# Second-choice scatter split in two, bias adds moved behind the scatters, earlier z matmuls on PE, and a finer final combine and store

A Trainium2 kernel in raw Bass, reviewed for correctness before it was run.

## The reference

~~~python
import numpy as np
import jax
import jax.numpy as jnp
def _softmax(x, axis=-1):
    return jax.nn.softmax(x, axis=axis)
def _gelu(x):
    return jax.nn.gelu(x, approximate=True)
def _silu(x):
    return jax.nn.silu(x)
def _sigmoid(x):
    return jax.nn.sigmoid(x)
def _layernorm(x, axis=-1, eps=1e-05):
    m = jnp.mean(x, axis=axis, keepdims=True)
    v = jnp.var(x, axis=axis, keepdims=True)
    return (x - m) / jnp.sqrt(v + eps)
def _scatter_add(tgt, idx, src, axis=0):
    return tgt.at[idx].add(src)
def _segment_sum(src, seg, n):
    return jax.ops.segment_sum(src, seg, n)
kernel_name = 'mk_prb_d1_jaxref_r8_edb984'
def setup_inputs(seed: int=0):
    np.random.seed(seed)
    _w = jnp.asarray
    def _L0_attn_setup():
        import jax, jax.numpy as jnp
        import numpy as np
        DIM = 128
        NUM_HEADS = 16
        HEAD_DIM = DIM // NUM_HEADS
        NB_FEATURES = 32
        def _kernel_feature_map(x, proj):
            z = jnp.einsum('bhtd,hdf->bhtf', x, proj)
            return jnp.exp(z - jnp.max(z, axis=-1, keepdims=True))
        key = jax.random.key(seed)
        k1, k2, k3, k4, k5 = jax.random.split(key, 5)
        x = jax.random.normal(k1, (4, 512, DIM), dtype=jnp.float32)
        w_qkv = jax.random.normal(k2, (DIM, 3 * DIM), dtype=jnp.float32) / np.sqrt(DIM)
        w_out = jax.random.normal(k3, (DIM, DIM), dtype=jnp.float32) / np.sqrt(DIM)
        b_out = jnp.zeros((DIM,), dtype=jnp.float32)
        proj = 0.05 * jax.random.normal(k4, (NUM_HEADS, HEAD_DIM, NB_FEATURES), dtype=jnp.float32)
        return {'x': x, 'w_qkv': w_qkv, 'w_out': w_out, 'b_out': b_out, 'proj': proj}
    _L0_attn_in = _L0_attn_setup()
    def _L0_ffn_setup():
        import jax, jax.numpy as jnp
        import numpy as np
        B, T, D, E, FF, K = (4, 128, 128, 8, 256, 2)
        SINKHORN_ITERS = 3
        def _sinkhorn(log_alpha, iters=SINKHORN_ITERS):
            for _ in range(iters):
                log_alpha = log_alpha - jax.nn.logsumexp(log_alpha, axis=-1, keepdims=True)
                log_alpha = log_alpha - jax.nn.logsumexp(log_alpha, axis=-2, keepdims=True)
            gates = jnp.exp(log_alpha)
            return gates / (jnp.sum(gates, axis=-1, keepdims=True) + 1e-08)
        key = jax.random.key(seed)
        ks = jax.random.split(key, 7)
        scale = 0.02
        return {'x': jax.random.normal(ks[0], (B, T, D), dtype=jnp.float32), 'router_w': jax.random.normal(ks[1], (E, D), dtype=jnp.float32) * scale, 'router_b': jnp.zeros((E,), dtype=jnp.float32), 'temperature': jnp.ones((1,), dtype=jnp.float32) * 0.5, 'wg': jax.random.normal(ks[2], (E, D, FF), dtype=jnp.float32) * scale, 'wp': jax.random.normal(ks[3], (E, D, FF), dtype=jnp.float32) * scale, 'wo': jax.random.normal(ks[4], (E, FF, D), dtype=jnp.float32) * scale}
    _L0_ffn_in = _L0_ffn_setup()
    _d = {'L0_attn_x': _L0_attn_in['x'], 'L0_attn_w_qkv': _L0_attn_in['w_qkv'], 'L0_attn_w_out': _L0_attn_in['w_out'], 'L0_attn_b_out': _L0_attn_in['b_out'], 'L0_attn_proj': _L0_attn_in['proj'], 'L0_ffn_router_w': _L0_ffn_in['router_w'], 'L0_ffn_router_b': _L0_ffn_in['router_b'], 'L0_ffn_temperature': _L0_ffn_in['temperature'], 'L0_ffn_wg': _L0_ffn_in['wg'], 'L0_ffn_wp': _L0_ffn_in['wp'], 'L0_ffn_wo': _L0_ffn_in['wo']}
    _x0 = _d['L0_attn_x']
    _d['L0_attn_x'] = jax.random.normal(jax.random.fold_in(jax.random.key(seed), 1), (16, 256, 128), dtype=_x0.dtype)
    del _x0
    return _d
def reference(L0_attn_x, L0_attn_w_qkv, L0_attn_w_out, L0_attn_b_out, L0_attn_proj, L0_ffn_router_w, L0_ffn_router_b, L0_ffn_temperature, L0_ffn_wg, L0_ffn_wp, L0_ffn_wo):
    def _L0_attn_ref(x, w_qkv, w_out, b_out, proj):
        import jax, jax.numpy as jnp
        import numpy as np
        DIM = 128
        NUM_HEADS = 16
        HEAD_DIM = DIM // NUM_HEADS
        NB_FEATURES = 32
        def _kernel_feature_map(x, proj):
            z = jnp.einsum('bhtd,hdf->bhtf', x, proj)
            return jnp.exp(z - jnp.max(z, axis=-1, keepdims=True))
        B, T, _ = x.shape
        qkv = x @ w_qkv
        q, k, v = jnp.split(qkv, 3, axis=-1)
        def to_heads(t):
            return t.reshape(B, T, NUM_HEADS, HEAD_DIM).transpose(0, 2, 1, 3)
        q, k, v = (to_heads(q), to_heads(k), to_heads(v))
        q_prime = _kernel_feature_map(q, proj)
        k_prime = _kernel_feature_map(k, proj)
        kv = jnp.einsum('bhtf,bhtd->bhfd', k_prime, v)
        k_sum = jnp.sum(k_prime, axis=2)
        z = 1.0 / (jnp.einsum('bhtf,bhf->bht', q_prime, k_sum) + 1e-06)
        out = jnp.einsum('bhtf,bhfd,bht->bhtd', q_prime, kv, z)
        out = out.transpose(0, 2, 1, 3).reshape(B, T, DIM)
        return out @ w_out + b_out
    def _L0_ffn_ref(x, router_w, router_b, temperature, wg, wp, wo):
        import jax, jax.numpy as jnp
        import numpy as np
        B, T, D, E, FF, K = (4, 128, 128, 8, 256, 2)
        SINKHORN_ITERS = 3
        def _sinkhorn(log_alpha, iters=SINKHORN_ITERS):
            for _ in range(iters):
                log_alpha = log_alpha - jax.nn.logsumexp(log_alpha, axis=-1, keepdims=True)
                log_alpha = log_alpha - jax.nn.logsumexp(log_alpha, axis=-2, keepdims=True)
            gates = jnp.exp(log_alpha)
            return gates / (jnp.sum(gates, axis=-1, keepdims=True) + 1e-08)
        temp = jnp.maximum(temperature, 0.1)
        scores = (jnp.einsum('btd,ed->bte', x, router_w) + router_b) / temp
        gates = _sinkhorn(scores)
        topk_vals, topk_idx = jax.lax.top_k(gates, K)
        topk_gates = topk_vals / (jnp.sum(topk_vals, axis=-1, keepdims=True) + 1e-08)
        g = jax.nn.relu(jnp.einsum('btd,edf->btef', x, wg))
        p = jnp.einsum('btd,edf->btef', x, wp)
        all_out = jnp.einsum('btef,efd->bted', g * p, wo)
        gathered = jnp.take_along_axis(all_out, topk_idx[..., None], axis=2)
        expert_out = jnp.sum(gathered * topk_gates[..., None], axis=2)
        return x + expert_out
    x = L0_attn_x
    xn = _layernorm(x, axis=-1)
    x = x + _L0_attn_ref(xn, L0_attn_w_qkv, L0_attn_w_out, L0_attn_b_out, L0_attn_proj) + _L0_ffn_ref(xn, L0_ffn_router_w, L0_ffn_router_b, L0_ffn_temperature, L0_ffn_wg, L0_ffn_wp, L0_ffn_wo)
    return x
_drawn_inputs = setup_inputs
def setup_inputs(seed=0):
    import zlib
    import numpy as np
    out = dict(_drawn_inputs(seed))
    spreads = {'L0_attn_b_out': (0.0, 0.465), 'L0_ffn_router_b': (0.0, 0.8)}
    factors = {'L0_attn_proj': 64.0,
     'L0_ffn_router_w': 8.0,
     'L0_ffn_wg': 8.0,
     'L0_ffn_wp': 8.0,
     'L0_ffn_wo': 8.0,
     'L0_attn_w_qkv': 4.113,
     'L0_attn_w_out': 4.08}
    for name, (base, spread) in spreads.items():
        noise = np.random.default_rng([zlib.crc32(name.encode()), seed]).standard_normal(out[name].shape)
        drawn = base * np.exp(spread * noise) if base else spread * noise
        out[name] = jnp.asarray(drawn.astype(out[name].dtype))
    for name, factor in factors.items():
        out[name] = (out[name] * factor).astype(out[name].dtype)
    return out
~~~

## The kernel before

This version passed the check below.

Parts that the change does not touch are left out, as marked.

~~~python
from contextlib import ExitStack
import concourse.bass as bass
from concourse import mybir
F32 = mybir.dt.float32
F32R = mybir.dt.float32r
I32 = mybir.dt.int32
ALU = mybir.AluOpType
ACT = mybir.ActivationFunctionType
AX_X = mybir.AxisListType.X
P = 128
LN_EPS = 1e-5
DEN_EPS = 1e-6
GATE_EPS = 1e-8
SINKHORN_ITERS = 3
SQRT_TABLE = "sqrt_and_others"
EXP_LN_TABLE = "natural_log_exp_and_others"
def build_program(nc, x, wqT, wkT, wv, w_out, b_out, proj, router_wT, router_b, temperature, w_expert, out):
    D = wv.shape[0]
    NT = x.shape[1] // D
    NB = NT // 2
    HEADS, F = 16, proj.shape[1]
    HD = D // HEADS
    E = router_wT.shape[1]
    FF = w_expert.shape[2] // 3
    FC = FF // P
    FEAT = HEADS * F
    CH = FEAT // P
    HC = HEADS // CH
    VC = HC * HD
    AUG = VC + HC
    TOPK = 2
    ST = 256
    SLOT_TILES = (NT * P * TOPK - E) // ST + E
    LOOP = 6
    GROUP = 4
    NG = NT // GROUP
    BY_ACT = 2
    LOOP_FROM = 2
    LINKS = 8
    EARLY = 14
    FLIGHT = 4
    PER_TWO = 10
    LEAD = 1
    YR = 16
    DX = D + 16
    USED = D + 2
    SPARE = SLOT_TILES * ST
    TOKENS = NT * P
    slots_x = nc.dram_tensor("slots_x", [SLOT_TILES * ST, DX], F32, kind="Internal").ap()
    rows_y = nc.dram_tensor("rows_y", [SLOT_TILES * ST + TOPK * TOKENS, D], F32, kind="Internal").ap()
    with ExitStack() as ctx:
        def sb(name, shape, dt=F32):
            return ctx.enter_context(nc.sbuf_tensor(name, shape, dt))
        def sem(name):
            return ctx.enter_context(nc.semaphore(name))
        ident = sb("ident", [P, P])
        ones = sb("ones", [P, P])
# ... lines 58 to 66 left out
        gap = sb("gap", [P, 2 * SLOT_TILES])
        acc = sb("acc", [P, NT, D])
        xn = sb("xn", [P, NT, DX])
        v_aug = sb("v_aug", [P, NT, CH * AUG])
        wqT_sb, wkT_sb, wv_sb, w_out_sb = (sb(n, [P, D]) for n in ("wqT_sb", "wkT_sb", "wv_sb", "w_out_sb"))
# ... lines 72 to 95 left out
        W = NT * E
# ... lines 97 to 128 left out
        bank = [ctx.enter_context(nc.psum_tensor(f"bank{i}", [P, 512], F32)) for i in range(8)]
        V_BANK, Z_BANK, QT_BANK, KV_BANK, ROUTE_BANK = 0, 1, 5, 6, 7
        ND = CH * AUG
# ... lines 132 to 173 left out
        N_FEATURE_WEIGHTS, N_WEIGHTS = 3, 5
# ... lines 175 to 212 left out
        def y_plane(k, g):
            whole = (xn, w_tile)[k][:, :, :].rearrange("p j d -> p (j d)")
            return whole[:, g * GROUP * D:(g + 1) * GROUP * D]
        def in_token_order(t, col):
            return t[:, :, col].rearrange("p (n two) -> p two n", two=2)
        def in_routing_order(t):
            return t[:, :].rearrange("p (two n) -> p two n", two=2)
        def store_group(engine, g, added, before):
            engine.wait_ge(added, TOPK * (before + 1))
            cols = slice(g * GROUP * D, (g + 1) * GROUP * D)
            engine.dma_start(out[:, cols], acc[:, g * GROUP:(g + 1) * GROUP, :].rearrange("p j d -> p (j d)"))\
                .then_inc(out_stored, 16)
        def combine(engine, k, g, added, before):
            engine.wait_ge(plane_landed[k][g], 16)
            if k == 1:
                engine.wait_ge(added, TOPK * before + 1)
            tiles = acc[:, g * GROUP:(g + 1) * GROUP, :].rearrange("p j d -> p (j d)")
            engine.tensor_tensor(tiles, y_plane(k, g), tiles, ALU.add).then_inc(added, 1)
# ... lines 231 to 243 left out
        def _(sp):
            for g in range(NG):
                cols = slice(g * GROUP * D, (g + 1) * GROUP * D)
                sp.dma_start(acc[:, g * GROUP:(g + 1) * GROUP, :].rearrange("p j d -> p (j d)"),
                             x[:, cols]).then_inc(x_landed[g], 16)
            for dst, src in ((wv_sb[:, :], wv), (w_out_sb[:, :], w_out), (b_out_sb[:, :], b_out.broadcast_to([P, D])),
                             (router_b_sb[:, :], router_b.broadcast_to([P, E])),
                             (temp_sb[:, :], temperature.broadcast_to([P, 1]))):
                sp.dma_start(dst, src).then_inc(weights_landed, 16)
            sp.wait_ge(zeros_set, 1)
            ZR = ST * SLOT_TILES // P
            for r in range(0, ZR, 2):
                rows = slots_x.rearrange("(p r) d -> p (r d)", p=P)
                sp.dma_start(rows[:, r * DX:(r + 2) * DX], zeros).then_inc(zeros_landed, 16)
            expert_reg = sp.alloc_register("expert_reg")
            xs = slots_x.rearrange("(k t p) d -> k p t d", t=2, p=P)
            def load_rows(k, q, r):
                if late(k, LOOP):
                    sp.wait_ge(y_copied, k - LOOP + 1)
                sp.dma_start(x_tile[r][:, :, :],
                             xs[bass.ds(k, 1), :, :, 0:USED].rearrange("a p t d -> (a p) t d"))\
                    .then_inc(rows_landed[r], 16)
            def load_weights(k, q, r):
                sp.reg_load(expert_reg, expert_i[0:1, bass.ds(k, 1)])
                e = bass.ds(sp.snap(expert_reg, min_val=0, max_val=E - 1), 1)
                if late(k, LOOP):
                    sp.wait_ge(y_ready, k - LOOP + 1)
                sp.dma_start(w_tile[:, r, :], w_expert[e, :, :].rearrange("a p n -> (a p) n"))\
                    .then_inc(w_landed[r], 16)
            def expert_step(q, r):
                weights, rows = ahead(LOOP - 1, q, r), ahead(4, q, r)
                if exists(weights[0]) and late(weights[0], LOOP):
                    load_weights(*weights)
                if exists(rows[0]):
                    load_rows(*rows)
            sp.wait_ge(zeros_landed, 16 * (ST * SLOT_TILES // P // 2))
            sp.wait_ge(experts_ready, 1)
            for k in range(LOOP):
                load_weights(*ahead(k, 0, 0))
            for i in range(FLIGHT):
                sp.wait_ge(scattered[i], 16 * NT * TOPK // FLIGHT)
            for k in range(4):
                load_rows(*ahead(k, 0, 0))
            experts(sp, expert_step)
            for n in range(YR):
                r = (SLOT_TILES + n) % YR
                sp.wait_ge(y_sent[r], 2 * 16 * len(range(r, SLOT_TILES, YR)))
            planes = rows_y[SPARE:SPARE + TOPK * TOKENS, :].rearrange("(k p j) d -> k p (j d)", k=TOPK, p=P)
            for n in range(NG // 2):
                for g in (n, NG // 2 + n):
                    for k in range(TOPK):
                        sp.dma_start(y_plane(k, g), planes[k, :, g * GROUP * D:(g + 1) * GROUP * D])\
                            .then_inc(plane_landed[k][g], 16)
            for g in range(NG // 2):
                store_group(sp, g, added_by_pool, g)
            sp.wait_ge(out_stored, 16 * NG)
        @block.gpsimd
        def _(pool):
            def row_after(k):
                pool.iota(xn[:, :, D], pattern=[[1, NT]], base=SPARE + k * TOKENS, channel_multiplier=NT,
                          allow_small_or_imprecise_dtypes=True).then_inc(meta_set, 1)
            pool.memset(head_of_row[:, :], 1.0).then_inc(head_set, 1)
            pool.memset(eps_tile[:, :], LN_EPS).then_inc(consts_set, 1)
            pool.memset(ones[:, :], 1.0).then_inc(consts_set, 1)
            pool.wait_ge(head_set, 1)
            pool.affine_select(out=head_of_row[:, :], in_=head_of_row[:, :], compare_op=ALU.is_ge, fill=0.0, base=0,
                               pattern=[[-HD, HEADS]], channel_multiplier=1).then_inc(head_set, 1)
            pool.memset(zeros, 0.0).then_inc(zeros_set, 1)
            pool.wait_ge(head_set, 2)
            pool.affine_select(out=head_of_row[:, :], in_=head_of_row[:, :], compare_op=ALU.is_ge, fill=0.0,
                               base=HD - 1, pattern=[[HD, HEADS]], channel_multiplier=-1).then_inc(head_set, 1)
            pool.memset(ident[:, :], 0.0).then_inc(zeros_set, 1)
            pool.memset(xn[:, :, D:DX], 0.0).then_inc(zeros_set, 1)
            pool.memset(earlier[:, :], 1.0).then_inc(zeros_set, 1)
            pool.memset(scan_keep[:, :, :], 1.0).then_inc(zeros_set, 1)
            pool.wait_ge(zeros_set, 5)
            pool.affine_select(out=ident[:, :], in_=ident[:, :], compare_op=ALU.not_equal, fill=1.0, base=0,
                               pattern=[[-1, P]], channel_multiplier=1).then_inc(ident_set, 1)
            pool.affine_select(out=earlier[:, :], in_=earlier[:, :], compare_op=ALU.is_ge, fill=0.0, base=-1,
                               pattern=[[1, P]], channel_multiplier=-1).then_inc(consts_set, 1)
            pool.wait_ge(consts_set, 3)
            pool.tensor_copy(earlier_r[:, :], earlier[:, :]).then_inc(consts_set, 1)
            pool.tensor_copy(ones_r[:, :], ones[:, :]).then_inc(consts_set, 1)
            row_after(0)
            pool.iota(spare_row[:, :], pattern=[[P, 2 * SLOT_TILES]], base=0, channel_multiplier=1,
                      allow_small_or_imprecise_dtypes=True).then_inc(consts_set, 1)
            pool.memset(scan_keep[:, :, 0:1], 0.0).then_inc(consts_set, 1)
            pool.iota(rank_of_expert[:, :], pattern=[[-1, E]], base=E, channel_multiplier=0,
                      allow_small_or_imprecise_dtypes=True).then_inc(consts_set, 1)
            pool.iota(tile_number[:, :, :], pattern=[[ST, SLOT_TILES], [0, E]], base=0, channel_multiplier=0,
                      allow_small_or_imprecise_dtypes=True).then_inc(consts_set, 1)
            for g in range(NG):
                pool.wait_ge(rstd_done, g + 1)
                for t in range(GROUP - BY_ACT):
                    j = g * GROUP + t
                    ins = pool.tensor_scalar(xn[:, j, 0:D], acc[:, j, :], moments[:, j, 0:1], rstd[:, j:j + 1],
                                             ALU.subtract, ALU.mult)
                ins.then_inc(xn_by_pool, 1)
            for g in range(NG):
                cols = slice(g * GROUP * P, (g + 1) * GROUP * P)
                pool.wait_ge(xnT_copied, g + 1)
                pool.tensor_copy(by_token_tile(xnT_high[:, cols]), xnT_group(g)).then_inc(xnT_rounded, 1)
# ... lines 346 to 351 left out
                pool.wait_ge(xnT_split, g + 1)
                pool.memset(v_group(g)[:, :, VC:AUG], 1.0).then_inc(ones_set, 1)
            def half_tile(n):
                return n // 2, slice(n % 2 * D // 2, (n % 2 + 1) * D // 2)
            def add_xn(n):
                j, cols = half_tile(n)
                pool.tensor_tensor(acc[:, j, cols], acc[:, j, cols], xn[:, j, cols], ALU.add).then_inc(base_added, 1)
            def add_bias(g):
                tiles = acc[:, g * GROUP:(g + 1) * GROUP, :]
                pool.tensor_tensor(tiles, tiles, over_tiles(b_out_sb, GROUP), ALU.add).then_inc(bias_added, 1)
            pool.wait_ge(weights_landed, 16 * N_WEIGHTS)
            pool.wait_ge(xn_by_pool, NG)
            pool.wait_ge(xn_by_act, NG)
            for g in range(NG - 2):
                set_ones(g)
                add_bias(g)
            pool.wait_ge(gates_exped, 1)
            parts = by_tile(gate_exp)
            for n in range(3):
                half, to = E >> (n + 1), (gate_half, gate_quarter, gate_sum)[n]
                if n >= 1:
                    pool.wait_ge(gates_summed, n)
                to = to[:, :].rearrange("p (i e) -> p i e", e=half)
                pool.tensor_tensor(to, parts[:, :, 0:half], parts[:, :, half:2 * half], ALU.add).then_inc(gates_summed, 1)
                parts = to
            pool.wait_ge(gates_summed, 3)
            pool.tensor_scalar(gate_sum[:, :], gate_sum[:, :], GATE_EPS, None, ALU.add).then_inc(gates_summed, 1)
            for g in range(NG - 2, NG):
                set_ones(g)
            pool.wait_ge(zeros_landed, 16 * (ST * SLOT_TILES // P // 2))
            pool.wait_ge(weights_set, TOPK)
            for k in range(TOPK):
                pool.wait_ge(slots_ready, k + 1)
                pool.wait_ge(bias_added, NG - 2)
                if k == 1:
                    pool.wait_ge(base_added, NT)
                    for i in range(FLIGHT):
                        pool.wait_ge(scattered[i], 16 * NT // FLIGHT)
                    for g in range(NG - 2, NG):
                        add_bias(g)
                    row_after(1)
                    pool.tensor_copy(in_token_order(xn, D + 1), in_routing_order(second_weight)).then_inc(meta_set, 1)
                    pool.wait_ge(meta_set, 3)
                for j in range(NT):
                    i = routing_tile(j)
                    n = k * NT + j
                    if n >= FLIGHT:
                        pool.wait_ge(scattered[n % FLIGHT], 16 * (n // FLIGHT))
                    pool.wait_ge(z_shifted, 4 * LOOP_FROM - LEAD + 8 * n // PER_TWO)
                    pool.indirect_dma_start(slots_x, bass.IndirectOffsetOnAxis(slot_i[k][:, i:i + 1], 0),
                                            xn[:, j, :], None).then_inc(scattered[n % FLIGHT], 16)
                    add_xn(n)
            def send_rows(k):
                pool.wait_ge(y_copied, k + 1)
                for t in range(2):
                    pool.indirect_dma_start(rows_y, bass.IndirectOffsetOnAxis(row_i[:, k, t:t + 1], 0), y_tile(k, t), None)\
                        .then_inc(y_sent[k % YR], 16)
                    pool.memset(gap[:, 2 * k + t:2 * k + t + 1], 0.0)
            pool.wait_ge(acc_added, EARLY - 1)
            for k in range(SLOT_TILES):
                send_rows(k)
            pool.wait_ge(acc_added, GROUP // 2 * (NG // 2))
            for n in range(NG // 2):
                for k in range(TOPK):
                    combine(pool, k, n, added_by_pool, n)
        CONSTS = 9
        @block.tensor
        def _(pe):
            def feature_weights():
                pe.wait_ge(diag_ready, 1)
                diag = proj_diag[:, :, :].rearrange("p h f -> p (h f)")
                pe.matmul(bank[2][:, :], wkT_sb[:, :], diag, start=True, stop=True).then_inc(w_feat_ready, 1)
                pe.matmul(bank[3][:, :], wqT_sb[:, :], diag, start=True, stop=True).then_inc(w_feat_ready, 1)
            def keep_warm(n, free_bank):
                for _ in range(n):
                    pe.matmul(bank[free_bank][:, 0:P], ones[:, :], ones[:, :], start=True, stop=True)
            def transposes(g):
                if g >= 2:
# ... lines 430 to 432 left out
                for t in range(GROUP):
                    mm = pe.transpose(bank[g % 2][:, t * P:(t + 1) * P], xn[:, g * GROUP + t, 0:D], ident[:, :])
                mm.then_inc(xnT_ready, 1)
            def router(g):
                pe.wait_ge(xnT_copied, g + 1)
                for t in range(GROUP):
                    j = g * GROUP + t
                    i = routing_tile(j)
                    mm = pe.matmul(bank[ROUTE_BANK][:, i * E:(i + 1) * E], xnT(j),
                                   router_sb[:, :], start=True, stop=True)
                mm.then_inc(scores_ready, 1)
            pe.wait_ge(consts_set, 2)
# ... lines 445 to 455 left out
            def z(n, f):
# ... lines 457 to 460 left out
                to, half, qk = bank[Z_BANK + n][:, :], n % 2, n // 2
                pe.matmul(to, xT(xnT_high, f, half), w_feat_high[:, qk, :], start=True, stop=False)
                pe.matmul(to, xT(xnT_high, f, half), w_feat_low[:, qk, :], start=False, stop=False)
                pe.matmul(to, xT(xnT_low, f, half), w_feat_high[:, qk, :], start=False, stop=True).then_inc(z_ready, 1)
            def values(g):
                if g == 0:
# ... lines 467 to 472 left out
            def kv(b, par):
                pe.wait_ge(feat_ready, 4 * b + 2)
                pe.wait_ge(v_copied, NG - 1 if b == 0 else NG)
                pe.wait_ge(ones_set, b // 2 + 1)
                if late(b, 1):
# ... lines 478 to 485 left out
            def qT(h, b, par, route):
# ... lines 487 to 489 left out
                elif h == 1:
                    pe.wait_ge(slots_ready, TOPK)
                    pe.wait_ge(qT_copied, 2 * b)
                elif late(b, 2):
                    pe.wait_ge(acc_added, b - 1)
                for c in range(CH):
                    mm = pe.transpose(bank[qT_bank(h, route)][:, c * P:(c + 1) * P],
                                      feat[par][2 + h][:, c * P:(c + 1) * P], ident[:, :])
                mm.then_inc(qT_ready, 1)
            def numden(b, par):
                pe.wait_ge(qT_copied, 2 * b + 2)
                pe.wait_ge(kv_masked, b + 1)
                for h in range(2):
                    for c in range(CH):
                        at = ND + (h * CH + c) * AUG
                        mm = pe.matmul(bank[KV_BANK][:, at:at + AUG], qT_sb[h][:, c * P:(c + 1) * P],
                                       kv_sb[par][:, c, :], start=True, stop=True)
                mm.then_inc(nd_ready, 1)
            def attention_T(b):
# ... lines 509 to 513 left out
            def project(b, last, route):
                pe.wait_ge(attT_copied, b + 1)
                if not last:
                    pe.wait_ge(qT_copied, 2 * b + (4 if route else 3))
                for h in range(2):
                    mm = pe.matmul(bank[QT_BANK][:, h * P:(h + 1) * P], attT[:, h * P:(h + 1) * P],
                                   w_out_sb[:, :], start=True, stop=True)
                mm.then_inc(proj_ready, 1)
            def route_link(n):
                part = n % 5
                if n < 0:
                    router(NG - 1)
                elif n >= 5 * SINKHORN_ITERS:
                    if n == 5 * SINKHORN_ITERS + 1:
                        pe.wait_ge(mask_ready, 1)
                        pe.matmul(bank[ROUTE_BANK][:, 0:W], earlier_r[:, :], mask[:, :], start=True, stop=True)
                        pe.matmul(bank[ROUTE_BANK][:, W:2 * W], ones_r[:, :], mask[:, :], start=True, stop=True)\
                            .then_inc(counts_ready, 1)
                elif part == 2:
                    values(2 * (n // 5))
                    pe.wait_ge(row_normed, n // 5 + 1)
# ... lines 535 to 537 left out
                    mm.then_inc(cols_in, 1)
                elif part == 4:
                    values(2 * (n // 5) + 1)
                    pe.wait_ge(col_normed, n // 5 + 1)
                    for h in range(2):
                        mm = pe.transpose(bank[ROUTE_BANK][:, W + h * P:W + (h + 1) * P],
                                          col_log[:, h * P:(h + 1) * P], ident[:, :])
                    mm.then_inc(rows_in, 1)
            def step(b, b_half, par, front=True, back=True, tail=True, route=False):
                f, f_par = b + 1, 1 - par
                link = LINKS * f if route else None
                if route and b < 0:
                    route_link(link - 1)
                if front:
                    z(0, f)
                elif back:
                    keep_warm(6, ROUTE_BANK)
                if route and b >= 0:
                    route_link(link - 1)
                if front:
                    z(1, f)
                if route:
                    for n in range(3):
                        route_link(link + n)
                    z(2, f)
                    route_link(link + 3)
                    route_link(link + 4)
                    z(3, f)
                    route_link(link + 5)
                    route_link(link + 6)
                if back:
                    if route:
                        values(NG - 2)
                        values(NG - 1)
                    kv(b, par)
                if tail:
                    attention_T(b - 1)
                if not front and back:
                    keep_warm(3, ROUTE_BANK)
                if back:
                    qT(0, b, par, route)
                if front and not route:
                    z(2, f)
                if back:
                    qT(1, b, par, route)
                if route and back:
                    route_link(link + LINKS)
                if front and not route:
                    z(3, f)
                if tail:
                    project(b - 1, last=not back, route=route)
                if not front and back:
                    keep_warm(3, Z_BANK)
                if back:
                    numden(b, par)
            pe.wait_ge(xnT_copied, NG)
            pe.wait_ge(w_feat_split, 2)
            attend_early(pe, step)
            def rows_T(k, q, r):
                pe.wait_ge(rows_landed[r], 16 * (q + 1))
                if late(k, 2):
                    pe.wait_ge(xT_low_ready, k - 1)
                for t in range(2):
                    mm = pe.transpose(bank[r % 2][:, t * P:(t + 1) * P], x_tile[r][:, t, 0:D], ident[:, :])
                mm.then_inc(xT_ready, 1)
            def up(k, q, r):
# ... lines 604 to 608 left out
                for half in range(2):
                    for c in range(FC):
                        cols = slice(half * FF + c * P, half * FF + (c + 1) * P)
                        to = bank[2 + 2 * half + par][:, c * ST:(c + 1) * ST]
                        pe.matmul(to, w_high[par][:, cols], xT_high[par][:, :], start=True, stop=False)
                        pe.matmul(to, w_high[par][:, cols], xT_low[par][:, :], start=False, stop=False)
                        mm = pe.matmul(to, w_low[par][:, cols], xT_high[par][:, :], start=False, stop=True)
                    mm.then_inc(up_ready, 1)
            def down(k, q, r):
# ... lines 618 to 626 left out
            def expert_step(q, r):
# ... lines 628 to 631 left out
                down(*ahead(0, q, r))
            pe.wait_ge(z_shifted, 4 * (EARLY + 1))
            pe.wait_ge(acc_added, EARLY - 1)
            keep_warm(6, 4)
            rows_T(0, 0, 0)
            rows_T(1, 0, 1)
            keep_warm(4, 4)
            up(0, 0, 0)
            pe.wait_ge(att_ready, EARLY)
            experts(pe, expert_step)
            attend_late(step)
        @block.scalar
        def _(act):
# ... lines 645 to 693 left out
            def route_link(n):
# ... lines 695 to 698 left out
                elif n < 5 * SINKHORN_ITERS:
# ... lines 700 to 706 left out
                    elif part == 3:
# ... lines 708 to 712 left out
                        copy_values(2 * it + 1)
            def step(b, b_half, par, front=True, back=True, tail=True, route=False):
                f, f_par = b + 1, 1 - par
                link = LINKS * f if route else None
# ... lines 717 to 720 left out
                links(0)
                if front:
                    features(0, f, f_par)
                links(1, 2)
                if front:
                    features(1, f, f_par)
                links(3, 4)
                if route:
                    features(2, f, f_par)
                    links(5, 6, 7)
                if back and route:
                    copy_values(NG - 2)
                    copy_values(NG - 1)
# ... lines 734 to 737 left out
                if back:
                    copy_qT(1, b, route)
                if front and not route:
                    features(2, f, f_par)
                if front:
                    features(3, f, f_par)
            def rows_high(k, q, r):
# ... lines 745 to 756 left out
                if late(k, 2):
                    act.wait_ge(hidden_ready, k - 1)
                act.activation(gate_act[r % 2][:, :], bank[2 + r % 2][:, :], ACT.Relu).then_inc(relu_done, 1)
            def expert_step(q, r):
                if exists(ahead(2, q, r)[0]):
                    rows_high(*ahead(2, q, r))
                    weights_high(*ahead(2, q, r))
                if exists(ahead(1, q, r)[0]):
                    relu(*ahead(1, q, r))
            attend_early(act, step, first_weights_high)
            for k in range(2):
                rows_high(k, 0, k)
            relu(0, 0, 0)
            experts(act, expert_step)
            attend_late(step)
            for n in range(NG // 2):
                store_group(act, NG // 2 + n, added_by_dve, n)
        @block.vector
        def _(dve):
            dve.memset(chunk_mask[:, :], 0.0).then_inc(chunk_mask_set, 1)
            dve.wait_ge(chunk_mask_set, 1)
            for m in range(HC):
                rows = slice(F * m, F * (m + 1))
                dve.memset(chunk_mask[rows, HD * m:HD * (m + 1)], 1.0).then_inc(chunk_mask_set, 1)
                dve.memset(chunk_mask[rows, VC + m:VC + m + 1], 1.0).then_inc(chunk_mask_set, 1)
            def statistics(g):
                dve.wait_ge(x_landed[g], 16)
                for t in range(GROUP):
                    ins = dve.bn_stats(stats[:, g * GROUP + t, :], acc[:, g * GROUP + t, :])
                ins.then_inc(stats_done, 1)
                dve.wait_ge(stats_done, g + 1)
                for t in range(GROUP):
                    ins = dve.bn_aggr(moments[:, g * GROUP + t, :], stats[:, g * GROUP + t, :])
                ins.then_inc(moments_done, 1)
            def scale_and_shift(g):
                tiles = slice(g * GROUP, (g + 1) * GROUP)
                dve.wait_ge(std_done, g + 1)
                dve.reciprocal(rstd[:, tiles], std[:, tiles]).then_inc(rstd_done, 1)
# ... lines 795 to 816 left out
            def z_max(n, f):
                dve.wait_ge(z_ready, 4 * f + n + 1)
                dve.tensor_reduce(neg_max[n][:, :], args(n), AX_X, ALU.max, negate=True).then_inc(z_negmax, 1)
            def z_shift(n, f):
                dve.wait_ge(z_negmax, 4 * f + n + 1)
# ... lines 822 to 834 left out
                dve.tensor_scalar(den[:, :, :], nd[:, :, VC:AUG], DEN_EPS, None, ALU.add).then_inc(den_step, 1)
            def invert(b):
                dve.wait_ge(den_step, 2 * b + 1)
                dve.reciprocal(inv_den[:, :, :], den[:, :, :]).then_inc(den_step, 1)
            def divide(b):
                dve.wait_ge(den_step, 2 * b + 2)
                if late(b, 1):
                    dve.wait_ge(attT_ready, b)
                dve.tensor_tensor(att[:, :].rearrange("p (c m d) -> p c m d", c=2 * CH, m=HC),
                                  nd[:, :, 0:VC].rearrange("p c (m d) -> p c m d", m=HC),
                                  inv_den[:, :, :].unsqueeze(3).broadcast_to([P, 2 * CH, HC, HD]), ALU.mult)\
                    .then_inc(att_ready, 1)
            def add_projection(b):
                dve.wait_ge(proj_ready, b + 1)
                dve.wait_ge(base_added, 4 * b + 4)
                if b == GROUP // 2 * (NG - 2):
                    dve.wait_ge(bias_added, NG)
                tiles = acc[:, bass.ds(2 * b, 2), :]
                dve.tensor_tensor(tiles, bank[QT_BANK][:, 0:2 * P].rearrange("p (t d) -> p t d", t=2), tiles, ALU.add)\
                    .then_inc(acc_added, 1)
            own = [0]
            def settle(ins):
                own[0] += 1
                ins.then_inc(route_step, 1)
                dve.wait_ge(route_step, own[0])
            def choose(k, values):
                settle(dve.tensor_reduce(top[k][:, :], by_tile(values), AX_X, ALU.max))
                settle(dve.tensor_tensor(by_tile(is_best), by_tile(values), wide(top[k], E), ALU.is_equal))
                settle(dve.tensor_tensor(by_tile(ranked), by_tile(is_best), over_tiles(rank_of_expert, NT), ALU.mult))
                settle(dve.tensor_reduce(best_rank[:, :], by_tile(ranked), AX_X, ALU.max))
                settle(dve.tensor_tensor(by_tile(chosen[k]), by_tile(ranked), wide(best_rank, E), ALU.is_equal))
            def route_link(n):
                it, part = n // 5, n % 5
                if n < 5 * SINKHORN_ITERS:
                    if part == 0:
                        if it == 0:
                            dve.wait_ge(scores_ready, NG)
# ... lines 872 to 874 left out
                            src = scores[:, :]
                        else:
                            dve.wait_ge(rows_in, it)
                            src = bank[ROUTE_BANK][:, W:2 * W]
                        src = src.rearrange("p (i e) -> p i e", e=E)
                        settle(dve.tensor_reduce(row_max[:, :], src, AX_X, ALU.max))
                        dve.tensor_tensor(by_tile(row_shift), src, wide(row_max, E), ALU.subtract)\
                            .then_inc(row_shifted, 1)
                    elif part == 1:
                        dve.wait_ge(row_exped, it + 1)
                        dve.tensor_reduce(row_sum[:, :], by_tile(row_exp), AX_X, ALU.add).then_inc(row_summed, 1)
                    elif part == 2:
                        dve.wait_ge(row_lned, it + 1)
                        dve.tensor_tensor(by_tile(row_log), by_tile(row_shift), wide(row_ln, E), ALU.subtract)\
                            .then_inc(row_normed, 1)
                    elif part == 3:
                        dve.wait_ge(cols_in, it + 1)
                        dve.tensor_reduce(col_negmax[:, :], bank[ROUTE_BANK][:, 0:W], AX_X, ALU.max, negate=True)\
                            .then_inc(col_maxed, 1)
                    elif part == 4:
                        dve.wait_ge(col_lned, it + 1)
                        dve.tensor_scalar(col_log[:, :], bank[ROUTE_BANK][:, 0:W], col_negmax[:, :], col_ln[:, :],
# ... lines 897 to 907 left out
            def share():
# ... lines 909 to 913 left out
                settle(dve.reciprocal(top_inv[:, :], top_sum[:, :]))
                dve.wait_ge(meta_set, 1)
                dve.tensor_tensor(in_token_order(xn, D + 1), in_routing_order(top[0]), in_routing_order(top_inv), ALU.mult)\
                    .then_inc(weights_set, 1)
                dve.tensor_tensor(second_weight[:, :], top[1][:, :], top_inv[:, :], ALU.mult).then_inc(weights_set, 1)
            def place():
                dve.wait_ge(counts_ready, 1)
# ... lines 921 to 937 left out
                dve.tensor_scalar(expert_i[:, :], expert_f[:, :], float(E - 1), None, ALU.min).then_inc(experts_ready, 1)
            def step(b, b_half, par, front=True, back=True, tail=True, route=False):
                f = b + 1
                link = LINKS * f if route else None
# ... lines 942 to 1030 left out
            attend_early(dve, step, first_weights_low)
            denominators(EARLY - 1)
            invert(EARLY - 1)
            divide(EARLY - 1)
            for k in range(2):
                rows_low(k, 0, k)
            multiply(0, 0, 0)
            dve.wait_ge(base_added, 2 * NT)
            for k in range(SLOT_TILES):
                expert_step(k // LOOP, k % LOOP)
            def combine_group(n):
                dve.wait_ge(acc_added, GROUP // 2 * (NG // 2 + n + 1))
                for k in range(TOPK):
                    combine(dve, k, NG // 2 + n, added_by_dve, n)
            for b in range(EARLY, NB):
                step(b, b // 2, b % 2, front=b + 1 < NB)
            combine_group(0)
            denominators(NB - 1)
            invert(NB - 1)
            divide(NB - 1)
            combine_group(1)
            combine_group(2)
            add_projection(NB - 1)
            combine_group(3)
def kernel(L0_attn_x, L0_attn_w_qkv, L0_attn_w_out, L0_attn_b_out, L0_attn_proj, L0_ffn_router_w, L0_ffn_router_b,
           L0_ffn_temperature, L0_ffn_wg, L0_ffn_wp, L0_ffn_wo):
    import numpy as np
    import concourse.bacc as bacc
    from concourse.bass_utils import run_bass_kernel_spmd
    x = np.asarray(L0_attn_x)
    B, T, D = x.shape
    NT = B * T // P
    w_qkv = np.asarray(L0_attn_w_qkv)
    wg, wp, wo = (np.asarray(a) for a in (L0_ffn_wg, L0_ffn_wp, L0_ffn_wo))
    E, _, FF = wg.shape
    wo_rows = wo.reshape(E, FF // P, P, D).transpose(0, 2, 1, 3).reshape(E, P, FF // P * D)
    arrays = {
        "x_dram": x.reshape(NT, P, D).transpose(1, 0, 2).reshape(P, NT * D),
        "wqT_dram": w_qkv[:, 0:D].T,
# ... lines 1070 to 1081 left out
    args = [nc.dram_tensor(n, a.shape, mybir.dt.from_np(a.dtype), kind="ExternalInput").ap() for n, a in arrays.items()]
    out = nc.dram_tensor("out_dram", (P, NT * D), F32, kind="ExternalOutput").ap()
# ... lines 1084 to 1088 left out
~~~

## The change

The change shortens the serial stretches around routing and at the tail. Pool no longer drains all first-choice scatters before rewriting the row and weight columns of `xn`. It rewrites tiles 0 to 23 first and the last eight later, and adds the output bias only after all scatters, for groups 0 to 5 once the projections of the group are in. PE issues all four z matmuls at the start of a non-route step. At the end, DVE combines group 7 before the last projection, so ACT can store the last two block pairs separately.

~~~diff
--- before.py
+++ after.py
@@ -38,8 +38,9 @@
     LOOP_FROM = 2
     LINKS = 8
     EARLY = 14
     FLIGHT = 4
+    SETTLED = 24
     PER_TWO = 10
     LEAD = 1
     YR = 16
     DX = D + 16
@@ -295,14 +296,22 @@
                         sp.dma_start(y_plane(k, g), planes[k, :, g * GROUP * D:(g + 1) * GROUP * D])\
                             .then_inc(plane_landed[k][g], 16)
             for g in range(NG // 2):
                 store_group(sp, g, added_by_pool, g)
-            sp.wait_ge(out_stored, 16 * NG)
+            sp.wait_ge(out_stored, 16 * (NG + 1))
         @block.gpsimd
         def _(pool):
-            def row_after(k):
-                pool.iota(xn[:, :, D], pattern=[[1, NT]], base=SPARE + k * TOKENS, channel_multiplier=NT,
-                          allow_small_or_imprecise_dtypes=True).then_inc(meta_set, 1)
+            def row_after(k, first, end):
+                pool.iota(xn[:, first:end, D], pattern=[[1, end - first]], base=SPARE + k * TOKENS + first,
+                          channel_multiplier=NT, allow_small_or_imprecise_dtypes=True).then_inc(meta_set, 1)
+            def second_choice(first, end, part):
+                for i in range(FLIGHT):
+                    pool.wait_ge(scattered[i], 16 * (end // FLIGHT))
+                row_after(1, first, end)
+                halves = slice(first // 2, end // 2)
+                pool.tensor_copy(in_token_order(xn, D + 1)[:, :, halves], in_routing_order(second_weight)[:, :, halves])\
+                    .then_inc(meta_set, 1)
+                pool.wait_ge(meta_set, 3 + 2 * part)
             pool.memset(head_of_row[:, :], 1.0).then_inc(head_set, 1)
             pool.memset(eps_tile[:, :], LN_EPS).then_inc(consts_set, 1)
             pool.memset(ones[:, :], 1.0).then_inc(consts_set, 1)
             pool.wait_ge(head_set, 1)
@@ -323,9 +332,9 @@
                                pattern=[[1, P]], channel_multiplier=-1).then_inc(consts_set, 1)
             pool.wait_ge(consts_set, 3)
             pool.tensor_copy(earlier_r[:, :], earlier[:, :]).then_inc(consts_set, 1)
             pool.tensor_copy(ones_r[:, :], ones[:, :]).then_inc(consts_set, 1)
-            row_after(0)
+            row_after(0, 0, NT)
             pool.iota(spare_row[:, :], pattern=[[P, 2 * SLOT_TILES]], base=0, channel_multiplier=1,
                       allow_small_or_imprecise_dtypes=True).then_inc(consts_set, 1)
             pool.memset(scan_keep[:, :, 0:1], 0.0).then_inc(consts_set, 1)
             pool.iota(rank_of_expert[:, :], pattern=[[-1, E]], base=E, channel_multiplier=0,
@@ -363,9 +372,8 @@
             pool.wait_ge(xn_by_pool, NG)
             pool.wait_ge(xn_by_act, NG)
             for g in range(NG - 2):
                 set_ones(g)
-                add_bias(g)
             pool.wait_ge(gates_exped, 1)
             parts = by_tile(gate_exp)
             for n in range(3):
                 half, to = E >> (n + 1), (gate_half, gate_quarter, gate_sum)[n]
@@ -381,21 +389,15 @@
             pool.wait_ge(zeros_landed, 16 * (ST * SLOT_TILES // P // 2))
             pool.wait_ge(weights_set, TOPK)
             for k in range(TOPK):
                 pool.wait_ge(slots_ready, k + 1)
-                pool.wait_ge(bias_added, NG - 2)
-                if k == 1:
-                    pool.wait_ge(base_added, NT)
-                    for i in range(FLIGHT):
-                        pool.wait_ge(scattered[i], 16 * NT // FLIGHT)
-                    for g in range(NG - 2, NG):
-                        add_bias(g)
-                    row_after(1)
-                    pool.tensor_copy(in_token_order(xn, D + 1), in_routing_order(second_weight)).then_inc(meta_set, 1)
-                    pool.wait_ge(meta_set, 3)
                 for j in range(NT):
                     i = routing_tile(j)
                     n = k * NT + j
+                    if k == 1 and j == 0:
+                        second_choice(0, SETTLED, 0)
+                    if k == 1 and j == SETTLED:
+                        second_choice(SETTLED, NT, 1)
                     if n >= FLIGHT:
                         pool.wait_ge(scattered[n % FLIGHT], 16 * (n // FLIGHT))
                     pool.wait_ge(z_shifted, 4 * LOOP_FROM - LEAD + 8 * n // PER_TWO)
                     pool.indirect_dma_start(slots_x, bass.IndirectOffsetOnAxis(slot_i[k][:, i:i + 1], 0),
@@ -406,8 +408,11 @@
                 for t in range(2):
                     pool.indirect_dma_start(rows_y, bass.IndirectOffsetOnAxis(row_i[:, k, t:t + 1], 0), y_tile(k, t), None)\
                         .then_inc(y_sent[k % YR], 16)
                     pool.memset(gap[:, 2 * k + t:2 * k + t + 1], 0.0)
+            for g in range(NG):
+                pool.wait_ge(acc_added, min(GROUP // 2 * (g + 1), EARLY - 1 if g < NG - 1 else EARLY - 2))
+                add_bias(g)
             pool.wait_ge(acc_added, EARLY - 1)
             for k in range(SLOT_TILES):
                 send_rows(k)
             pool.wait_ge(acc_added, GROUP // 2 * (NG // 2))
@@ -555,8 +560,11 @@
                 if route and b >= 0:
                     route_link(link - 1)
                 if front:
                     z(1, f)
+                if front and not route:
+                    z(2, f)
+                    z(3, f)
                 if route:
                     for n in range(3):
                         route_link(link + n)
                     z(2, f)
@@ -575,16 +583,12 @@
                 if not front and back:
                     keep_warm(3, ROUTE_BANK)
                 if back:
                     qT(0, b, par, route)
-                if front and not route:
-                    z(2, f)
                 if back:
                     qT(1, b, par, route)
                 if route and back:
                     route_link(link + LINKS)
-                if front and not route:
-                    z(3, f)
                 if tail:
                     project(b - 1, last=not back, route=route)
                 if not front and back:
                     keep_warm(3, Z_BANK)
@@ -768,10 +772,15 @@
                 rows_high(k, 0, k)
             relu(0, 0, 0)
             experts(act, expert_step)
             attend_late(step)
-            for n in range(NG // 2):
+            for n in range(NG // 2 - 1):
                 store_group(act, NG // 2 + n, added_by_dve, n)
+            act.wait_ge(added_by_dve, TOPK * (NG // 2))
+            for b in range(NB - 2, NB):
+                act.wait_ge(acc_added, b + 1)
+                act.dma_start(out[:, 2 * b * D:2 * (b + 1) * D], acc[:, 2 * b:2 * b + 2, :].rearrange("p j d -> p (j d)"))\
+                    .then_inc(out_stored, 16)
         @block.vector
         def _(dve):
             dve.memset(chunk_mask[:, :], 0.0).then_inc(chunk_mask_set, 1)
             dve.wait_ge(chunk_mask_set, 1)
@@ -846,9 +855,9 @@
                     .then_inc(att_ready, 1)
             def add_projection(b):
                 dve.wait_ge(proj_ready, b + 1)
                 dve.wait_ge(base_added, 4 * b + 4)
-                if b == GROUP // 2 * (NG - 2):
+                if b == EARLY - 1:
                     dve.wait_ge(bias_added, NG)
                 tiles = acc[:, bass.ds(2 * b, 2), :]
                 dve.tensor_tensor(tiles, bank[QT_BANK][:, 0:2 * P].rearrange("p (t d) -> p t d", t=2), tiles, ALU.add)\
                     .then_inc(acc_added, 1)
@@ -1049,10 +1058,13 @@
             invert(NB - 1)
             divide(NB - 1)
             combine_group(1)
             combine_group(2)
+            dve.wait_ge(acc_added, NB - 1)
+            for k in range(TOPK):
+                combine(dve, k, NG - 1, added_by_dve, NG // 2 - 1)
+            dve.wait_ge(added_by_dve, TOPK * (NG // 2))
             add_projection(NB - 1)
-            combine_group(3)
 def kernel(L0_attn_x, L0_attn_w_qkv, L0_attn_w_out, L0_attn_b_out, L0_attn_proj, L0_ffn_router_w, L0_ffn_router_b,
            L0_ffn_temperature, L0_ffn_wg, L0_ffn_wp, L0_ffn_wo):
     import numpy as np
     import concourse.bacc as bacc
~~~

## The check

The check is the build for the chip, then a run in the instruction-level simulator with its race detector on. The run must end, and the outputs must be finite and agree with the reference within bounds. The ways it can end:

A. it passes
B. a data race: two accesses to the same memory (SBUF, PSUM or DRAM) that nothing orders, a PSUM bank conflict among them
C. a semaphore race: a wait that different increments can meet, or an increment or clear that is not ordered with a wait and can change what the wait sees
D. deadlock or hang: instructions wait on each other for ever, whether the build finds the cycle, the simulator stops, or the run times out
E. NaN or inf turns up in an output or on the way
F. wrong values: finite, but they differ from the reference by more than the check allows
G. a read of memory that was never written or still holds another tile's data, or an access out of bounds
H. the build refuses the kernel: no space, an operand or instruction that the hardware rules do not allow, or a check of the builder such as low-precision accumulation
I. the chip stops the program with an error

## The review, before the run

Sizes: NT=32, NB=16, NG=8, EARLY=14, SLOT_TILES=39, FLIGHT=4.

**`meta_set`.** `row_after(0, 0, NT)` gives 1, part 0 gives 2 and 3, and part 1 gives 4 and 5. The wait `3 + 2 * part` asks for 3, then 5. Safe.

**Rewriting `xn` columns D and D+1.** Part 0 waits for 96 on each `scattered[i]`, so first-choice scatters 0..23 are finished. Any still in flight are 28..31, which read other tiles. Part 1 waits for 128, so all 32 are done; second-choice scatters then in flight read tiles below 24. The iota base includes `first`. `halves` 0:12 maps to tiles 0..23, and 12:16 to 24..31. Safe.

**PE order.** z uses banks 1..4, and z(2) and z(3) already preceded kv and qT in route steps, so z must carry its own bank waits. DVE consumes the old z contents in the previous step, so no cycle appears. `z_ready` still rises in order n=0..3. Safe as far as shown.

**Tail.** `acc_added` 15 precedes the group 7 combine, and `added_by_dve` 8 precedes `add_projection(15)`. ACT waits for 8 and then for 15 and 16. Stores number 4+3+2=9, matching `16 * (NG + 1)`. Safe.

**Bias against projections.** The `acc_added` waits come to 2,4,6,8,10,12,13,12. `add_projection(13)` runs late with an integer b and waits for `bias_added` 8. Pool needs only 13, which the early steps reach. No deadlock, and the cross-engine order holds.

**Bias against Pool's own `add_xn`.** This is the doubtful place. `add_bias(g)` reads and writes `acc` tiles 4g..4g+3, which `add_xn` wrote on the same engine.
- Groups 0..5 are ordered through DVE. `add_projection(b)` waits for `base_added` 4b+4, and Pool then waits for `acc_added` 2g+2.
- Group 6 gets 52 from `acc_added` 13. `add_xn` 52..55 are covered because the `meta_set` 5 wait follows them in Pool order.
- Group 7 covers tiles 28..31, written by `add_xn` 56..63. Its wait is min(16, 12)=12, already met by group 6's 13. DVE had then seen only `base_added` 52.

After the `meta_set` 5 wait Pool waits, up to `add_bias(7)`, only on `scattered`, `z_shifted` and `acc_added`, and none of these proves that `add_xn(63)` finished. DVE's `wait_ge(base_added, 2 * NT)` does not return to Pool before `add_bias(7)`.

**Bias against Pool's combine.** `add_bias(0..3)` is followed by `combine(pool, 0, n)` on the same tiles. Pool used to wait for `bias_added`; that wait is gone. `acc_added` 8 is older than the biases, and `plane_landed` descends from sends issued after them, which does not prove that they completed.

The rest of the kernel orders such pairs on one engine. Examples are `pool.wait_ge(gates_summed, n)`, `pool.wait_ge(xn_by_pool, NG)`, `if k == 1: engine.wait_ge(added, ...)` and a fresh `gap` column for every memset. That suggests the detector does not take Pool program order as completion. If it does accept same-partition Pool order, the change passes: in time, seven long adds separate the group 7 pair.

**Numerics and build.** Only the order of fp32 additions changes, and the new slices are ordinary access patterns.

Least trusted: `add_bias(NG - 1)` after `add_xn` 56..63, then `add_bias(0..3)` before Pool's combine.

A 0.36, B 0.54, C 0.02, D 0.04, E 0.01, F 0.01, G 0.01, H 0.01, I 0.00.

Forecast: B.

## The result

The version failed with a data race.

~~~text
RaceCondition: Single-core race (core 0)
READ(acc) without proper synchronization with prior op WRITE(acc) which is Pool instruction #186, but this READ is only synchronized with Pool instructions through #184.
Prior Instruction I-923 :  PL TensorTensor out=[dt.float32@acc_set+3584:[[4096, 128], [1, 64]]] in=[dt.float32@acc_set+3584:[[4096, 128], [1, 64]], dt.float32@xn_set+4032:[[4608, 128], [1, 64]]] op=AluOpType.add  update:S[base_added]++1
Current Instruction I-981 :  PL TensorTensor wait:S[acc_added]>=12 out=[dt.float32@acc_set+3584:[[4096, 128], [1, 512]]] in=[dt.float32@acc_set+3584:[[4096, 128], [1, 512]], dt.float32@b_out_sb_set:[[128, 128], [0, 4], [1, 128]]] op=AluOpType.add  update:S[bias_added]++1
~~~

## The repair

A later version passed the same check. Against the failing version:

~~~diff
--- before.py
+++ after.py
@@ -403,24 +403,26 @@
                     pool.indirect_dma_start(slots_x, bass.IndirectOffsetOnAxis(slot_i[k][:, i:i + 1], 0),
                                             xn[:, j, :], None).then_inc(scattered[n % FLIGHT], 16)
                     add_xn(n)
             def send_rows(k):
                 pool.wait_ge(y_copied, k + 1)
                 for t in range(2):
                     pool.indirect_dma_start(rows_y, bass.IndirectOffsetOnAxis(row_i[:, k, t:t + 1], 0), y_tile(k, t), None)\
                         .then_inc(y_sent[k % YR], 16)
                     pool.memset(gap[:, 2 * k + t:2 * k + t + 1], 0.0)
+            pool.wait_ge(base_added, 2 * NT)
             for g in range(NG):
-                pool.wait_ge(acc_added, min(GROUP // 2 * (g + 1), EARLY - 1 if g < NG - 1 else EARLY - 2))
+                pool.wait_ge(acc_added, min(GROUP // 2 * (g + 1), EARLY - 1))
                 add_bias(g)
             pool.wait_ge(acc_added, EARLY - 1)
             for k in range(SLOT_TILES):
                 send_rows(k)
+            pool.wait_ge(bias_added, NG)
             pool.wait_ge(acc_added, GROUP // 2 * (NG // 2))
             for n in range(NG // 2):
                 for k in range(TOPK):
                     combine(pool, k, n, added_by_pool, n)
         CONSTS = 9
         @block.tensor
         def _(pe):
             def feature_weights():
                 pe.wait_ge(diag_ready, 1)
~~~

## Which parts matter

Each of these was run through the same check:

- only the part of the repair at lines 412 to 413 (from `for g in range(NG):`) of the failing version: failed with a data race, as before
- only the part of the repair at lines 418 to 418 (from `pool.wait_ge(acc_added, GROUP // 2 * (NG // 2))`) of the failing version: failed with a data race, as before

## Why

The fault is on one engine, Pool, in how `add_bias` is ordered after `add_xn`. The change moved every `add_bias` behind the scatter loop. It also dropped Pool's own waits `pool.wait_ge(bias_added, NG - 2)` and `pool.wait_ge(base_added, NT)`.

**The pair in the message.** `acc` has 128 elements per tile, so offset 3584 is tile 28. The `xn` offset 4032 is 28 × 144, the same tile, since `DX = D + 16`. The prior write covers 64 elements and updates `base_added`, so it is the first half of tile 28, which is `add_xn(56)`. The current instruction covers 512 elements from 3584 and updates `bias_added`, so it is `add_bias(7)` on tiles 28 to 31.

**Why nothing orders them.** The wait before `add_bias(g)` is `min(GROUP // 2 * (g + 1), EARLY - 1 if g < NG - 1 else EARLY - 2)`. It gives 2, 4, 6, 8, 10, 12, 13 and 12 for groups 0 to 7.
- About `add_xn`, an `acc_added` count of b + 1 up to 13 proves only what `add_projection(b)` waited for, `dve.wait_ge(base_added, 4 * b + 4)`.
- Pool's highest count, 13, therefore proves `base_added` 52.
- Pool's `meta_set` 5 wait stands just before the scatter of n = 56 (k = 1, j = `SETTLED`). It covers instructions up to the `tensor_copy` ahead of it, hence `add_xn` up to 55.
- The message puts the synchronised frontier at #184 and the write at #186. That fits the `tensor_copy`, then the indirect DMA, then `add_xn(56)`, though the numbering itself is not printed.
- No later Pool wait before `add_bias(7)` depends on `add_xn(56)` to `add_xn(63)` having finished. DVE's `dve.wait_ge(base_added, 2 * NT)` does not return to Pool before the bias loop ends.

Groups 0 to 6 come earlier in Pool order and were not reported. The counts above cover them.

**The second pair.** `add_bias(0)` to `add_bias(3)` write tiles that `combine(pool, k, n, ...)` later reads and writes on Pool. The Pool waits between the bias adds and the first combine are `acc_added` 13 and 8, which no bias add has to precede, `y_copied` in the sends, and `plane_landed`. The only DVE wait on `bias_added` shown is in `add_projection(13)`, which shows up as `acc_added` 14, and Pool never waits for 14. The wait on `added` in `combine(pool, 1, 0, ...)` comes after the first combine and, by the same reasoning as for `meta_set` 5, covers the bias adds for the later ones. By the code the pair left open is therefore `add_bias(0)` before `combine(pool, 0, 0, ...)`.

**The repair.** `pool.wait_ge(base_added, 2 * NT)` makes Pool wait for all 64 `add_xn` completions, which closes the reported pair. `pool.wait_ge(bias_added, NG)` makes Pool wait for all eight bias adds before any combine. Both are real completion waits on the producing instructions, so they establish the order rather than only quieting the report.

The part at lines 412 to 413, read as the `base_added` wait together with the simplified `min`, still failed with a data race. So did the `bias_added` part alone. Both parts are needed. The messages of those two runs are not printed, so the second pair is an inference from the code and from what each part leaves open.

The simplified `min` raises group 7's wait from 12 to 13, which Pool had already met for group 6. Even 13 proves only `base_added` 52, so by the code it cures nothing. A repair with the two new waits and the old `min` is not run.

The PE reordering, the finer stores, DVE's early group 7 combine and the iota split were left as they stood in the version that passed. None of them is part of the repair.

## On a chip

Probably only the checker objects, but nothing shown settles it. The Trainium skill's GPSIMD Engine Reference describes stale reads where a Pool instruction reads partitions that a different Q7 core wrote in the preceding one; here both adds use the same partitions in the same cores, and by the code `add_bias(0)` to `add_bias(6)` run between `add_xn(63)` and `add_bias(7)`. That page does not say that a core's earlier SBUF write has landed before its own later read without a wait.

## The review in hindsight

The review forecast B and named both pairs. The deciding step was to carry the counts through to the last group: "Its wait is min(16, 12)=12, already met by group 6's 13. DVE had then seen only `base_added` 52." With that it placed the `meta_set` 5 wait exactly after `add_xn` 55, so the first uncovered half tile is 56, which is the write the tool reports.

It also saw that removing Pool's `bias_added` wait left the combine open. The run of the first repair part alone agrees with that, since it still failed with a race.

The main doubt it left open was whether the detector accepts Pool program order on the same partitions. It judged this from the code, by the waits the kernel already places between Pool instructions, and that reading was right.

## What to carry to other kernels

When same-engine work on Pool, DVE or ACT is moved past a loop, list the completion waits that went away with it, and find for each pair on one buffer a wait or an explicit drain that proves the producer complete. About this engine's own writes, a wait on another engine's counter proves only what that engine had itself waited for, so work out the number for the last group as well as the first. After one pair is closed, check the next consumer of the same buffer: here either half of the repair alone still raced.
